# A change to a kernel

A Trainium2 kernel in raw Bass for eight cores. Each change is traced through the code before it is run; then its result is given, and at the end why.

## The inputs

From the reference program:

~~~python
kernel_name = 'mk_recurrent_d1_jaxref_1024_553e65'
def setup_inputs(seed: int = 0):
    np.random.seed(seed)
    _w = jnp.asarray
    def _L0_attn_setup():
        import jax, jax.numpy as jnp
        import numpy as np
        B, T, D = (4, 2048, 1024)
        H, DK = (8, 64)
        EPS = 1e-06
        def _xavier(key, shape):
            fan_in, fan_out = (shape[1], shape[0])
            lim = float(np.sqrt(6.0 / (fan_in + fan_out)))
            return jax.random.uniform(key, shape, jnp.float32, -lim, lim)
        def _phi(u):
            return jax.nn.elu(u) + 1.0
        key = jax.random.key(seed)
        ks = jax.random.split(key, 7)
        x = jax.random.normal(ks[0], (B, T, D), jnp.float32)
        W_Q = _xavier(ks[1], (H * DK, D))
        W_K = _xavier(ks[2], (H * DK, D))
        W_V = _xavier(ks[3], (H * DK, D))
        W_g_w = _xavier(ks[4], (H * DK, D))
        W_g_b = jax.random.normal(ks[5], (H * DK,), jnp.float32) * 0.02
        W_O = _xavier(ks[6], (D, H * DK))
        decay_log = jnp.zeros((H,), jnp.float32)
        return {'x': x, 'W_Q': W_Q, 'W_K': W_K, 'W_V': W_V, 'W_g_w': W_g_w, 'W_g_b': W_g_b, 'W_O': W_O, 'decay_log': decay_log}
    _L0_attn_in = _L0_attn_setup()
    def _L0_ffn_setup():
        import jax, jax.numpy as jnp
        import numpy as np
        import math
        BETA = 0.9
        THRESHOLD = 1.0
        NUM_STEPS = 5
        ALPHA = 2.0
        @jax.custom_vjp
        def spike_fn(u):
            return (u > 0).astype(u.dtype)
        def _spike_fwd(u):
            return (spike_fn(u), u)
        def _spike_bwd(u, g):
            s = jnp.pi / 2.0 * ALPHA * u
            return (g * (ALPHA / 2.0) / (1.0 + s * s),)
        spike_fn.defvjp(_spike_fwd, _spike_bwd)
        key = jax.random.key(seed)
        k1, k2, k3 = jax.random.split(key, 3)
        n_embd = 1024
        x = jax.random.normal(k1, (4, 2048, n_embd), dtype=jnp.float32)
        W_fc = jax.random.normal(k2, (4 * n_embd, n_embd), dtype=jnp.float32) / math.sqrt(n_embd)
        W_proj = jax.random.normal(k3, (n_embd, 4 * n_embd), dtype=jnp.float32) / math.sqrt(4 * n_embd)
        return {'x': x, 'W_fc': W_fc, 'W_proj': W_proj}
    _L0_ffn_in = _L0_ffn_setup()
    _d = {
        "L0_attn_x": _L0_attn_in["x"],
        "L0_attn_W_Q": _L0_attn_in["W_Q"],
        "L0_attn_W_K": _L0_attn_in["W_K"],
        "L0_attn_W_V": _L0_attn_in["W_V"],
        "L0_attn_W_g_w": _L0_attn_in["W_g_w"],
        "L0_attn_W_g_b": _L0_attn_in["W_g_b"],
        "L0_attn_W_O": _L0_attn_in["W_O"],
        "L0_attn_decay_log": _L0_attn_in["decay_log"],
        "L0_ffn_W_fc": _L0_ffn_in["W_fc"],
        "L0_ffn_W_proj": _L0_ffn_in["W_proj"],
    }
    _x0 = _d["L0_attn_x"]
    _d["L0_attn_x"] = jax.random.normal(jax.random.fold_in(jax.random.key(seed), 1), (8, 4096, 1024), dtype=_x0.dtype)
    del _x0
    return _d
~~~

## The kernel

This version passes the check below. Parts that the changes do not touch are left out, as marked.

~~~python
import numpy as np
import ml_dtypes
import concourse.bass as bass
import concourse.mybir as mybir
from concourse.bass_utils import run_bass_kernel_spmd
F32 = mybir.dt.float32
BF16 = mybir.dt.bfloat16
AF = mybir.ActivationFunctionType
ALU = mybir.AluOpType
P = 128
D = 1024
FH = 512
H = 8
DKH = 64
FF = 4096
CH = 128
SW = 4 * CH
NFT = FF // P
EPS_LN = 1e-5
EPS_AT = 1e-6
THS = [0.24419428096993973, 0.4639691338428854, 0.6861859295255306,
       0.9059607823984763, 1.0839784132255623]
def build_program(T):
    NCH = T // CH
    NS = NCH // 4
    NB = 8 * NS
    NG = 16 * NS
    assert T % SW == 0 and NS >= 2
    nc = bass.Bass("TRN2", target_bir_lowering=False)
    def din(name, shape, dt):
        return nc.dram_tensor(name, shape, dt, kind="ExternalInput").ap()
    x_d = din("x_tok", [NCH, P, D], F32)
    wq_d = din("wq", [P, 8 * FH], F32)
    wk_d = din("wk", [P, 8 * FH], F32)
    wv_d = din("wv", [P, 8 * FH], F32)
    wg_d = din("wg", [P, 8 * FH], F32)
    wo_d = din("wo", [P, 4 * D], F32)
    fc_d = din("fc", [P, 8 * FF], F32)
    pj_d = din("pj", [P, 32 * D], F32)
    cb_d = din("cb", [P, 4 * P], BF16)
    cf_d = din("cf", [P, 5], F32)
    cr_d = din("cr", [1, P + H], F32)
    out_d = nc.dram_tensor("out", [NCH, P, D], F32, kind="ExternalOutput").ap()
    xr_s = nc.dram_tensor("xr_s", [NS, P, 8 * SW], BF16, kind="Internal").ap()
    yb_s = nc.dram_tensor("yb_s", [NCH, P, FH], BF16, kind="Internal").ap()
    main = [nc.sbuf_base + (-nc.sbuf_base) % 64, nc.sbuf_usable_end]
    def sb(name, width, dt, region, parts=P):
        nb = (width * (4 if dt == F32 else 2) + 31) // 32 * 32
        off = region[0]
        region[0] += nb
        assert region[0] <= region[1], (name, region)
        return nc.alloc_sbuf_tensor_at(name, [parts, width], dt, offset=off)
    fc = sb("fc_sb", 8 * FF, BF16, main)
    def pj_region(lo, hi):
        return [a_pj + lo * D * 2, a_pj + hi * D * 2]
    a_pj = main[0]
    pj = sb("pj_sb", 32 * D, BF16, main)
# ... lines 58 to 60 left out
    wv = sb("wv_sb", 8 * FH, BF16, main)
    wg = sb("wg_sb", 8 * FH, BF16, main)
# ... lines 63 to 70 left out
    DMASK = sb("DMASK", H * P, BF16, main)
    GQF = sb("GQF", FH, BF16, main)
    dla = sb("dla", H, F32, main, parts=1)
    lgn = sb("lgn", H, F32, main, parts=1)
    NLGB = sb("NLGB", H, F32, main)
    NLGF = sb("NLGF", 4, F32, main)
    G128C = sb("G128C", 4, F32, main)
    KGC = sb("KGC", H, F32, main)
    MHALF = sb("MHALF", 1, F32, main)
    STATS = [sb(f"stats{i}", 8, F32, main) for i in range(4)]
    BN = [sb(f"bn{i}", 12, F32, main) for i in range(2)]
    DN = [sb(f"DN{i}", 8, F32, main) for i in range(2)]
    RC = [sb(f"RC{i}", 8, F32, main) for i in range(2)]
    XR = [None, None]
    XR[(NS + 1) % 2] = sb("XRA", 8 * SW, BF16, pj_region(8, 12))
    a_xb = pj_region(12, 16)
    XB = [sb(f"XB{i}", D, F32, a_wo if i < 2 else a_xb) for i in range(4)]
    a_xn = pj_region(16, 18)
    XN = [sb(f"XN{i}", D, BF16, a_xn) for i in range(2)]
    a_e = pj_region(18, 20)
    E = [sb(f"E{i}", FH, BF16, a_e) for i in range(4)]
# ... lines 92 to 94 left out
    QG = [sb(f"QG{i}", FH, BF16, a_vk) for i in range(2)]
    SB = sb("SB", 4 * 65, BF16, a_vk)
    SD = sb("SD", 4 * 65, F32, a_vk)
    XR[NS % 2] = XRF0 = sb("XRB", 8 * SW, BF16, pj_region(28, 32))
    a_t1, a_t2 = list(main), list(main)
    QF = [sb(f"QF{i}", 4 * SW, BF16, a_t1) for i in range(2)]
    KF = [sb(f"KF{i}", 4 * SW, BF16, a_t1) for i in range(2)]
    TH = [sb(f"TH{i}", 4 * SW, BF16, a_t1) for i in range(2)]
    AT = [sb(f"AT{i}", 2 * FH, BF16, a_t1) for i in range(2)]
    YN = [sb(f"YN{i}", FH, BF16, a_t1) for i in range(2)]
    YB = [sb(f"YB{i}", FH, BF16, a_t1) for i in range(2)]
    XRF1 = sb("XRF1", 8 * SW, BF16, a_t2)
    YBF = sb("YBF", 4 * SW, BF16, a_t2)
    AC = [sb(f"AC{i}", FH, BF16, a_t2) for i in range(2)]
    TG = [sb(f"TG{i}", FH, BF16, a_t2) for i in range(2)]
    GG = [sb(f"GG{i}", FH, BF16, a_t2) for i in range(2)]
    XO = [sb(f"XO{i}", FH, F32, a_t2) for i in range(3)]
    OT = [sb(f"OT{i}", FH, F32, a_t2) for i in range(3)]
    assert a_t2[0] <= a_t1[0]
    RL = [sb(f"RL{i}", FH, BF16, a_t1) for i in range(2)]
    HF = sb("HF", NFT * SW, BF16, a_q)
    bank = [nc.alloc_psum_tensor(f"pb{i}", [P, FH], F32)[:] for i in range(4)]
    two = [nc.alloc_psum_tensor(f"pb{i}", [P, 2 * FH], F32) for i in (4, 6)]
# ... lines 118 to 120 left out
    TB = bank[3].bitcast(BF16)
    sem = nc.alloc_semaphore
    d_cr, d_cf, d_cb = sem("d_cr"), sem("d_cf"), sem("d_cb")
    d_wq = [sem(f"d_wq{i}") for i in range(4)]
    d_wt = {n: [sem(f"d_{n}{i}") for i in range(2)] for n in ("wk", "wv", "wg", "wo")}
# ... lines 126 to 129 left out
    d_ys = [sem(f"d_ys{i}") for i in range(2)]
    d_xl, d_yl = sem("d_xl"), sem("d_yl")
    d_xo = [sem(f"d_xo{i}") for i in range(3)]
    d_out = [sem(f"d_out{i}") for i in range(3)]
    p_xt, p_kt, p_sc, p_ca, p_g, p_o, p_st, p_yt, p_lg = [
        sem("p_" + n) for n in ("xt", "kt", "sc", "ca", "g", "o", "st", "yt", "lg")]
    v_bn, v_xr, v_k2, v_at, v_qf, v_kf, v_dn, v_rc, v_yn, v_sb, v_yb, v_su, v_nl = [
        sem("v_" + n) for n in
        ("bn", "xr", "k2", "at", "qf", "kf", "dn", "rc", "yn", "sb", "yb", "su", "nl")]
    a_xn0, a_sum, a_sq, a_rl, a_ex, a_v, a_th, a_su, a_tb = [
        sem("a_" + n) for n in ("xn0", "sum", "sq", "rl", "ex", "v", "th", "su", "tb")]
    g_ve, g_rs, g_nm, g_mean, g_var, g_rstd, g_xn, g_qg, g_sd, g_su = [
        sem("g_" + n) for n in ("ve", "rs", "nm", "mean", "var", "rstd", "xn", "qg", "sd", "su")]
    p_fc, p_pj, p_wo = [sem("p_" + n) for n in ("fc", "pj", "wo")]
    a_rf, a_tg = [sem("a_" + n) for n in ("rf", "tg")]
    v_h, v_ac, v_gg, v_ot, v_end = [sem("v_" + n) for n in ("h", "ac", "gg", "ot", "end")]
    g_ot = sem("g_ot")
    def tok(b, c, n):
        return b[:].rearrange("p (a b) -> p a b", b=SW)[:, 0:n, c % 4 * CH:(c % 4 + 1) * CH]
    def tiles(ap, n, w=P):
        return ap[:, 0:n * w].rearrange("p (a b) -> p a b", b=w)
    KINDS = "qkvg"
    NE = 20
    GORDER = ([(0, kind, i) for kind in "qkv" for i in range(4)]
              + [(0, "g", 0), (0, "g", 1)] + [(1, "q", i) for i in range(4)]
              + [(0, "g", 2), (0, "g", 3)]
              + [(1, kind, i) for i in range(4) for kind in "kvg"]
              + [(s, kind, i) for s in range(2, NS) for i in range(4) for kind in KINDS])
    GBANK0 = (0, 1, 2, 4, 5, 6, 7, 0, 1, 2, 4, 5, 6, 4, 0, 1, 2, 7, 5, 6)
    GNUM = {key: n for n, key in enumerate(GORDER)}
    PORDER = [key for key in GORDER if key[1] in "qk"]
    PNUM = {key: n for n, key in enumerate(PORDER)}
    def gnum(s, kind, i):
        return GNUM[s, kind, i]
    def gbank(g):
        return GBANK0[g] if g < NE else (g - NE) % 3
    def gprev(g):
        for o in range(g - 1, -1, -1):
            if gbank(o) == gbank(g):
                return o
        return None
    def evac(g):
        s, kind, i = GORDER[g]
        return {"q": v_qf, "k": v_kf, "v": a_v, "g": a_th}[kind], 4 * s + i + 1
    def pnum(s, kind, i):
        return PNUM[s, kind, i]
    def pdone(n):
        s, kind, i = PORDER[n]
        return {"q": v_qf, "k": v_kf}[kind], 4 * s + i + 1
    def xn_ready(c):
        return (a_xn0, c + 1) if c < 8 else (g_xn, c - 7)
    def fbank(f):
        return bank[gbank(NG + f)]
    def out_rows(n, ap):
        return ap[n // 2][:, (n % 2) * FH:(n % 2 + 1) * FH]
    def pe_program(e):
        def xt(c):
            e.wait_ge(*xn_ready(c))
            for k in range(8):
                m = e.transpose(TB[:, k * P:(k + 1) * P], XN[c % 2][:, k * P:(k + 1) * P],
                                identb)
            m.then_inc(p_xt, 1)
        def bank_free(g):
            if gprev(g) is not None:
                e.wait_ge(*evac(gprev(g)))
        def qkg(s, kind, i, lo=0, hi=SW):
            g = gnum(s, kind, i)
            w = {"q": wq, "k": wk, "g": wg}[kind]
            for dk in range(8):
                m = e.matmul(bank[gbank(g)][:, lo:hi],
                             w[:, (i * 8 + dk) * P:(i * 8 + dk + 1) * P],
                             XR[s % 2][:, dk * SW + lo:dk * SW + hi],
                             start=dk == 0, stop=dk == 7)
            if hi == SW:
                m.then_inc(p_g, 1)
        def vgroup(s, i):
            g = gnum(s, "v", i)
            for dk in range(8):
                if s == 0 and i == 0 and dk % 4 == 0:
                    e.wait_ge(d_wt["wv"][dk // 4], 16)
                lo = dk * SW + i * CH
                m = e.matmul(bank[gbank(g)], XR[s % 2][:, lo:lo + CH],
                             wv[:, dk * FH:(dk + 1) * FH], start=dk == 0, stop=dk == 7)
            m.then_inc(p_g, 1)
        def ktr(c):
            kf = tok(KF[c // 4 % 2], c, 4)
            for k in range(4):
                m = e.transpose(TB[:, k * P:(k + 1) * P], kf[:, k, :], identb)
            m.then_inc(p_kt, 1)
        def scores(c):
            kf, qf = tok(KF[c // 4 % 2], c, 4), tok(QF[c // 4 % 2], c, 4)
            for p_ in range(4):
                for r_ in range(2):
                    q0, q1 = r_ * DKH, (r_ + 1) * DKH
                    m = e.matmul(bank[4 + r_][:, p_ * P:(p_ + 1) * P],
                                 kf[q0:q1, p_, :], qf[q0:q1, p_, :],
                                 start=True, stop=True, tile_position=(q0, 0))
            m.then_inc(p_sc, 1)
        def carried(c):
            for p_ in range(4):
                for r_ in range(2):
                    q0, q1 = r_ * DKH, (r_ + 1) * DKH
                    m = e.matmul(bank[6 + r_][:, p_ * 65:(p_ + 1) * 65],
                                 QG[c % 2][q0:q1, p_ * P:(p_ + 1) * P],
                                 SB[q0:q1, p_ * 65:(p_ + 1) * 65],
                                 start=p_ == 0, stop=False, tile_position=(q0, 0))
            m.then_inc(p_ca, 1)
        def outs(c):
            for p_ in range(4):
                for r_ in range(2):
                    h = 2 * p_ + r_
                    m = e.matmul(bank[6 + r_][:, p_ * 65:(p_ + 1) * 65],
                                 AT[c % 2][:, r_ * FH + p_ * P:r_ * FH + (p_ + 1) * P],
                                 V65[c % 8][:, h * 65:(h + 1) * 65], start=False,
                                 stop=p_ == 3)
            m.then_inc(p_o, 1)
        def state(c):
            for p_ in range(4):
                lo = p_ % 2 * 130
                m = e.matmul(bank[6 + p_ // 2][:, lo:lo + 130],
                             K2[c % 2][:, p_ * P:(p_ + 1) * P],
                             V65[c % 8][:, p_ * 130:(p_ + 1) * 130], start=True, stop=True)
            m.then_inc(p_st, 1)
        def ytr(c):
            for k in range(4):
                m = e.transpose(TB[:, k * P:(k + 1) * P], YN[c % 2][:, k * P:(k + 1) * P],
                                identb)
            m.then_inc(p_yt, 1)
        def fcs(f):
# ... lines 259 to 266 left out
            if s == 0 and ft % 2 == 0:
                e.wait_ge(d_fc[ft // 2], 16)
            for dk in range(8):
                m = e.matmul(fbank(f), fc[:, (ft * 8 + dk) * P:(ft * 8 + dk + 1) * P],
                             xr[:, dk * SW:(dk + 1) * SW], start=dk == 0, stop=dk == 7)
            m.then_inc(p_fc, 1)
        def pjs(n, lo=0, hi=NFT):
            s, t, d = n // 8, n % 8 // 2, n % 2
            if lo == 0:
                if n >= 3:
                    e.wait_ge(v_ac, 5 * (n - 3) + 5)
                elif n == 0:
                    e.wait_ge(v_yb, NCH)
                else:
                    e.wait_ge(v_at, NCH)
            for ft in range(lo, hi):
                if n % 8 == 0 and ft in (0, 16):
                    e.wait_ge(v_h, 32 * s + 16 + ft)
                if n == 0 and ft % 2 == 0:
                    e.wait_ge(d_pj[ft // 2], 16)
                m = e.matmul(bank[3 + n % 3],
                             HF[:, ft * SW + t * CH:ft * SW + (t + 1) * CH],
                             pj[:, ft * D + d * FH:ft * D + (d + 1) * FH],
                             start=ft == 0, stop=ft == NFT - 1)
            if hi == NFT:
                m.then_inc(p_pj, 1)
        def wom(n):
            s, t, d = n // 8, n % 8 // 2, n % 2
            if n == 0:
                e.wait_ge(d_wt["wo"][0], 16)
                e.wait_ge(d_wt["wo"][1], 16)
                e.wait_ge(v_sb, 2 * NCH + 1)
            if n % 8 == 0:
                e.wait_ge(d_yl, 16 * (s + 1))
            if n >= 2:
                e.wait_ge(v_ot, n - 1)
            for ft in range(4):
                lo = t * FH + ft * P
                m = e.matmul(bank[6 + n % 2], YBF[:, lo:lo + P],
                             wo[:, ft * D + d * FH:ft * D + (d + 1) * FH],
                             start=ft == 0, stop=ft == 3)
            m.then_inc(p_wo, 1)
        e.wait_ge(d_cb, 16)
        xt(0)
        e.wait_ge(v_xr, 1)
        xt(1)
        e.wait_ge(v_su, 3)
        e.matmul(bank[7][:, 0:H], onesr, lgn[:], start=True, stop=True).then_inc(p_lg, 1)
        e.wait_ge(v_xr, 2)
        for i in range(4):
# ... lines 317 to 324 left out
        for i in range(4):
            qkg(0, "q", i, 2 * CH, SW)
        for i in range(4):
            if i % 2 == 0:
                e.wait_ge(d_wt["wk"][i // 2], 16)
            if gnum(0, "k", i) == 6:
                e.wait_ge(v_nl, 1)
            bank_free(gnum(0, "k", i))
            qkg(0, "k", i)
        for i in range(4):
            bank_free(gnum(0, "v", i))
            vgroup(0, i)
        xt(4)
        e.wait_ge(v_xr, 5)
        xt(5)
        e.wait_ge(v_xr, 6)
        for j in range(4):
            bank_free(gnum(1, "q", j))
            qkg(1, "q", j, 0, 2 * CH)
        e.wait_ge(d_wt["wg"][0], 16)
        for i in range(2):
            bank_free(gnum(0, "g", i))
            qkg(0, "g", i)
        xt(6)
        e.wait_ge(v_xr, 7)
        xt(7)
        e.wait_ge(v_xr, 8)
        for j in range(4):
            qkg(1, "q", j, 2 * CH, SW)
        e.wait_ge(d_wt["wg"][1], 16)
        for i in range(2, 4):
            bank_free(gnum(0, "g", i))
            qkg(0, "g", i)
        for s in range(1, NS + 1):
            for i in range(4):
                ca, cx = 4 * (s - 1) + i, 4 * (s + 1) + i
                def group(kind):
                    if s < NS:
                        bank_free(gnum(s, kind, i))
                        if kind == "v":
                            vgroup(s, i)
                        else:
                            qkg(s, kind, i)
                    else:
                        fcs(4 * i + KINDS.index(kind))
                def nextx():
                    if cx < NCH:
                        e.wait_ge(v_k2, ca + 1)
                        xt(cx)
# ... lines 374 to 412 left out
        for s in range(NS):
# ... lines 414 to 416 left out
            if s == 0:
                wom(0)
                wom(1)
                pjs(0, 0, 28)
                pjs(1, 0, 28)
                pjs(0, 28)
                pjs(1, 28)
                for n in range(2, 8):
                    pjs(n)
                    wom(n)
            else:
                for n in range(8 * s, min(8 * s + 8, NB - 2)):
                    wom(n)
                    pjs(n)
        for n in (NB - 2, NB - 1):
            pjs(n)
        for n in (NB - 2, NB - 1):
            wom(n)
    def act_program(e):
        def xnorm0(c):
            if c >= 2:
                e.wait_ge(p_xt, c - 1)
            st = STATS[c % 4]
            e.activation(XN[c % 2][:], XB[c % 4][:], AF.Identity, scale=st[:, 4:5],
                         bias=st[:, 5:6])._wait_ge(g_nm, c + 1).then_inc(a_xn0, 1)
        def lnsum(c):
            e.wait_ge(d_xb[c % 4], 16 * (c // 4 + 1))
            e.wait_ge(p_xt, c - 1)
            e.activation(XN[c % 2][:], XB[c % 4][:], AF.Identity,
                         accum_out=STATS[c % 4][:, 0:1]).then_inc(a_sum, 1)
        def lnsq(c):
            e.wait_ge(a_sum, c - 7)
            e.wait_ge(g_mean, c - 7)
            st = STATS[c % 4]
            e.activation(XN[c % 2][:], XB[c % 4][:], AF.Square, bias=st[:, 1:2],
                         accum_out=st[:, 2:3]).then_inc(a_sq, 1)
        def phi(s, kind, i):
            n, g = pnum(s, kind, i), gnum(s, kind, i)
            ea, eb = E[2 * (n % 2)], E[2 * (n % 2) + 1]
            if n >= 2:
                e.wait_ge(a_ex, n - 1)
            e.activation(ea[:], bank[gbank(g)], AF.Relu, scale=-1.0
                         )._wait_ge(p_g, g + 1).then_inc(a_rl, 1)
            if n >= 2:
                e.wait_ge(*pdone(n - 2))
            e.activation(eb[:], ea[:], AF.Exp, scale=-1.0)._wait_ge(a_rl, n + 1
                                                                     ).then_inc(a_ex, 1)
        def vcopy(s, i):
            c, g = 4 * s + i, gnum(s, "v", i)
            if c >= 8:
                e.wait_ge(p_st, c - 7)
            else:
                e.wait_ge(v_sb, 1)
            v3 = V65[c % 8][:].rearrange("p (h w) -> p h w", w=65)[:, :, 0:DKH]
            e.activation(v3, tiles(bank[gbank(g)], H, DKH), AF.Copy
                         )._wait_ge(p_g, g + 1).then_inc(a_v, 1)
        def gate(s, i):
            g = gnum(s, "g", i)
            if s >= 2 and i == 0:
                e.wait_ge(v_yb, 4 * (s - 1))
            e.activation(TH[s % 2][:, i * SW:(i + 1) * SW], bank[gbank(g)], AF.Tanh,
                         scale=0.5, bias=bgh[:, i:i + 1]
                         )._wait_ge(p_g, g + 1).then_inc(a_th, 1)
        def relu(f):
            e.wait_ge(p_fc, f + 1)
            if f >= 2:
                e.wait_ge(v_h, f - 1)
            e.activation(RL[f % 2][:], fbank(f), AF.Relu).then_inc(a_rf, 1)
        def tanh(n):
            if n >= 2:
                e.wait_ge(v_gg, n - 1)
            e.activation(TG[n % 2][:], AC[n % 2][:], AF.Tanh, scale=0.1
                         )._wait_ge(v_ac, 5 * n + 5).then_inc(a_tg, 1)
        e.dma_start(out=cr[:], in_=cr_d).then_inc(d_cr, 16)
        e.dma_start(out=cf[:], in_=cf_d).then_inc(d_cf, 16)
        e.wait_ge(d_cr, 16)
        e.activation(dla[:], dls, AF.Abs).then_inc(a_su, 1)
        e.wait_ge(a_su, 1)
        e.activation(lgn[:], dla[:], AF.Exp, scale=-1.0).then_inc(a_su, 1)
        e.wait_ge(v_su, 1)
        e.activation(lgn[:], lgn[:], AF.Ln).then_inc(a_su, 1)
        for c in range(4):
            xnorm0(c)
        for kind in "qk":
            for i in range(4):
                phi(0, kind, i)
        e.wait_ge(v_su, 6)
        e.activation(G128C[:], NLGF[:], AF.Exp, scale=128.0).then_inc(a_tb, 1)
        for h in range(H):
            e.activation(KGC[:, h:h + 1], r127, AF.Exp, scale=NLGB[:, h:h + 1]
                         ).then_inc(a_tb, 1)
        vcopy(0, 0)
        for ft in range(4):
            e.activation(GQF[:, ft * P:(ft + 1) * P], r1t, AF.Exp, scale=NLGF[:, ft:ft + 1]
                         ).then_inc(a_tb, 1)
        vcopy(0, 1)
        xnorm0(4)
        vcopy(0, 2)
        for h in range(H):
            o = ((h % 2) * 4 + h // 2) * P
            e.activation(DMASK[:, o:o + P], tsc, AF.Exp, scale=NLGB[:, h:h + 1]
                         ).then_inc(a_tb, 1)
        vcopy(0, 3)
        for c in range(5, 8):
            xnorm0(c)
        gate(0, 0)
        gate(0, 1)
        if NCH > 8:
            lnsum(8)
            lnsq(8)
        for i in range(4):
            phi(1, "q", i)
        gate(0, 2)
        gate(0, 3)
        for s in range(1, NS):
            for i in range(4):
                cn = 4 * (s + 1) + i + 1
                if s > 1:
                    phi(s, "q", i)
                if cn < NCH and s > 1:
                    lnsum(cn)
                phi(s, "k", i)
                if cn < NCH and s == 1:
                    lnsum(cn)
                if cn < NCH:
                    lnsq(cn)
                vcopy(s, i)
                gate(s, i)
        for s in range(NS):
            for f in range(32 * s, 32 * s + 32):
                relu(f)
                if s and f % 32 == 4:
                    tanh(8 * s - 1)
            for n in range(8 * s, 8 * s + 7):
                tanh(n)
        tanh(NB - 1)
    def dve_program(e):
        def bn(c):
            e.wait_ge(d_xb[c % 4], 16 * (c // 4 + 1))
            if c >= 2:
                e.wait_ge(v_bn, 3 * (c - 2) + 3)
            for h in range(2):
                e.bn_stats(out=BN[c % 2][:, 6 * h:6 * h + 6],
                           in_=XB[c % 4][:, h * FH:(h + 1) * FH]).then_inc(v_bn, 1)
            e.bn_aggr(out=STATS[c % 4][:, 1:3],
                      in_=BN[c % 2][:].rearrange("p (h w) -> p h w", w=6)
                      )._wait_ge(v_bn, 3 * c + 2).then_inc(v_bn, 1)
        def xrcopy(c):
            s = c // 4
            if s >= 2 and c % 4 == 0:
                e.wait_ge(d_xs[s % 2], 16 * (s // 2))
            e.tensor_copy(out=tok(XR[s % 2], c, 8), in_=tiles(TB, 8)
                          )._wait_ge(p_xt, c + 1).then_inc(v_xr, 1)
        def phi(s, kind, i):
            n = pnum(s, kind, i)
            dst = {"q": QF, "k": KF}[kind][s % 2]
            if kind == "q" and i == 0 and s >= 2:
                e.wait_ge(g_qg, 4 * (s - 1))
            e.scalar_tensor_tensor(
                out=dst[:, i * SW:(i + 1) * SW], in0=bank[gbank(gnum(s, kind, i))],
                scalar=0.0, in1=E[2 * (n % 2) + 1][:], op0=ALU.max, op1=ALU.add
                )._wait_ge(a_ex, n + 1).then_inc(pdone(n)[0], 1)
        def k2(c):
            e.tensor_tensor(out=tiles(K2[c % 2], H, DKH), in0=tiles(TB, H, DKH),
                            in1=KGC[:].unsqueeze(2).to_broadcast([P, H, DKH]), op=ALU.mult
                            )._wait_ge(p_kt, c + 1).then_inc(v_k2, 1)
        def att(c):
            e.tensor_tensor(out=AT[c % 2][:], in0=two[0][:], in1=DMASK[:], op=ALU.mult
                            )._wait_ge(p_sc, c + 1).then_inc(v_at, 1)
        def norm(c):
            dn, rc = DN[c % 2][:], RC[c % 2][:]
            e.tensor_scalar_add(out=dn.rearrange("p (r w) -> p r w", r=2).unsqueeze(3),
                                in0=outs8[:, :, :, 64:65], scalar1=2.0 * EPS_AT
                                )._wait_ge(p_o, c + 1).then_inc(v_dn, 1)
            e.reciprocal(out=rc, in_=dn)._wait_ge(v_dn, c + 1).then_inc(v_rc, 1)
            e.tensor_tensor(
                out=YN[c % 2][:].rearrange("p (w r e) -> p r w e", r=2, e=DKH),
                in0=outs8[:, :, :, 0:DKH],
                in1=rc.rearrange("p (r w) -> p r w", r=2).unsqueeze(3).to_broadcast(
                    [P, 2, 4, DKH]), op=ALU.mult)._wait_ge(v_rc, c + 1).then_inc(v_yn, 1)
        def quads(ap):
            return ap.rearrange("p (b j x) -> p b j x", b=2, x=65)
        def sbd(c):
            e.wait_ge(g_sd, c + 1)
            for r_ in range(2):
                q0, q1 = r_ * DKH, (r_ + 1) * DKH
                new = two[1][q0:q1, :].rearrange("p (b x) -> p b x", b=2)[
                    :, :, 0:260].rearrange("p b (j x) -> p b j x", x=130)[
                    :, :, :, r_ * 65:(r_ + 1) * 65]
                e.tensor_tensor(out=quads(SB[q0:q1, :]), in0=new, in1=quads(SD[q0:q1, :]),
                                op=ALU.add)._wait_ge(p_st, c + 1).then_inc(v_sb, 1)
        def ybm(c):
            if c >= 2:
                e.wait_ge(d_ys[c % 2], 16 * (c // 2))
            if c % 4 == 0:
                e.wait_ge(a_th, c + 4)
            e.scalar_tensor_tensor(out=tiles(YB[c % 2], 4), in0=tok(TH[c // 4 % 2], c, 4),
                                   scalar=1.0, in1=tiles(TB, 4), op0=ALU.add, op1=ALU.mult
                                   )._wait_ge(p_yt, c + 1).then_inc(v_yb, 1)
        def hmul(f):
            s, ft = f // 32, f % 32
            if ft == 0:
                if s:
                    e.wait_ge(p_pj, 8 * s)
                else:
                    e.wait_ge(p_g, NG)
            e.tensor_tensor(out=HF[:, ft * SW:(ft + 1) * SW], in0=RL[f % 2][:],
                            in1=fbank(f), op=ALU.mult)._wait_ge(a_rf, f + 1
                                                                ).then_inc(v_h, 1)
        def count(n, k):
            y, ac = bank[3 + n % 3], AC[n % 2]
            if k == 0:
                if n >= 2:
                    e.wait_ge(a_tg, n - 1)
                    e.wait_ge(v_gg, n - 1)
                e.tensor_scalar(out=ac[:], in0=y, scalar1=THS[0], scalar2=1.0,
                                op0=ALU.is_gt, op1=ALU.mult)._wait_ge(p_pj, n + 1
                                                                      ).then_inc(v_ac, 1)
            else:
                e.scalar_tensor_tensor(out=ac[:], in0=y, scalar=THS[k], in1=ac[:],
                                       op0=ALU.is_gt, op1=ALU.add
                                       )._wait_ge(v_ac, 5 * n + k).then_inc(v_ac, 1)
        def gg(n):
            if n >= 2:
                e.wait_ge(v_ot, n - 1)
            e.scalar_tensor_tensor(out=GG[n % 2][:], in0=TG[n % 2][:], scalar=1.0,
                                   in1=AC[n % 2][:], op0=ALU.add, op1=ALU.mult
                                   )._wait_ge(a_tg, n + 1).then_inc(v_gg, 1)
        def ot(n):
            e.wait_ge(v_gg, n + 1)
            if n >= 3:
                e.wait_ge(d_out[n % 3], 16 * (n // 3))
            e.scalar_tensor_tensor(out=OT[n % 3][:], in0=bank[6 + n % 2], scalar=0.1,
                                   in1=GG[n % 2][:], op0=ALU.mult, op1=ALU.mult
                                   )._wait_ge(p_wo, n + 1).then_inc(v_ot, 1)
        e.wait_ge(a_su, 2)
        e.tensor_scalar_add(out=lgn[:], in0=lgn[:], scalar1=1.0).then_inc(v_su, 1)
# ... lines 654 to 658 left out
        e.wait_ge(a_su, 3)
        e.tensor_tensor(out=lgn[:], in0=lgn[:], in1=dla[:], op=ALU.add).then_inc(v_su, 1)
        xrcopy(0)
        bn(2)
# ... lines 663 to 665 left out
        e.wait_ge(p_lg, 1)
        e.tensor_scalar_mul(out=NLGB[:], in0=bank[7][:, 0:H], scalar1=-1.0).then_inc(v_nl, 1)
        xrcopy(3)
        e.wait_ge(v_nl, 1)
        for r_ in range(2):
# ... lines 671 to 676 left out
        for v in V65:
            e.memset(tiles(v, H, 65)[:, :, 64:65], 2.0)
        e.memset(SB[:], 0.0).then_inc(v_sb, 1)
        for kind in "qk":
            for i in range(4):
                phi(0, kind, i)
        bn(4)
        bn(5)
        bn(6)
        xrcopy(4)
        xrcopy(5)
        bn(7)
        e.wait_ge(a_tb, 21)
        e.tensor_tensor(out=tiles(DMASK, H), in0=tiles(DMASK, H),
                        in1=zmask.unsqueeze(1).to_broadcast([P, H, P]), op=ALU.mult
                        ).then_inc(v_su, 1)
        xrcopy(6)
        xrcopy(7)
        for i in range(4):
            phi(1, "q", i)
        e.wait_ge(v_su, 7)
        for s in range(1, NS + 1):
            for i in range(4):
                ca, cx = 4 * (s - 1) + i, 4 * (s + 1) + i
# ... lines 701 to 704 left out
                elif s > 1:
                    phi(s, "q", i)
                if cx < NCH and s > 1:
                    xrcopy(cx)
                if s < NS:
                    phi(s, "k", i)
# ... lines 711 to 723 left out
        for s in range(NS):
            for f in range(32 * s, 32 * s + 32):
                if s:
                    i = f % 32
                    if i < 5:
                        count(8 * s - 1, i)
                    hmul(f)
                    if i == 6:
                        gg(8 * s - 1)
                    if i == 7:
                        ot(8 * s - 1)
            for n in range(8 * s, 8 * s + 7):
                for k in range(5):
                    count(n, k)
                gg(n)
                if n < NB - 2:
                    ot(n)
        for k in range(5):
            count(NB - 1, k)
        ot(NB - 2)
        gg(NB - 1)
        ot(NB - 1)
        e.wait_ge(d_xo[(NB - 1) % 3], 16 * ((NB - 1) // 3 + 1))
        e.tensor_tensor(out=OT[(NB - 1) % 3][:], in0=OT[(NB - 1) % 3][:],
                        in1=XO[(NB - 1) % 3][:], op=ALU.add)._wait_ge(v_ot, NB
                                                                      ).then_inc(v_end, 1)
    def pool_program(e):
        def scale_bias(c):
            st = STATS[c % 4]
            e.tensor_scalar(out=st[:, 3:4], in0=st[:, 2:3], scalar1=1.0, scalar2=EPS_LN,
                            op0=ALU.mult, op1=ALU.add)._wait_ge(v_bn, 3 * c + 3
                                                                ).then_inc(g_ve, 1)
            e.tensor_tensor(out=st[:, 4:5], in0=st[:, 3:4], in1=MHALF[:], op=ALU.pow
                            )._wait_ge(g_ve, c + 1).then_inc(g_rs, 1)
            e.tensor_scalar(out=st[:, 5:6], in0=st[:, 1:2], scalar1=st[:, 4:5],
                            scalar2=-1.0, op0=ALU.mult, op1=ALU.mult
                            )._wait_ge(g_rs, c + 1).then_inc(g_nm, 1)
        def stats_mean(c):
            st = STATS[c % 4]
            e.tensor_scalar(out=st[:, 1:2], in0=st[:, 0:1], scalar1=-1.0 / D, scalar2=0.0,
                            op0=ALU.mult, op1=ALU.add)._wait_ge(a_sum, c - 7
                                                                ).then_inc(g_mean, 1)
        def xnorm(c):
            st = STATS[c % 4]
            e.tensor_scalar(out=st[:, 3:4], in0=st[:, 2:3], scalar1=1.0 / D, scalar2=EPS_LN,
                            op0=ALU.mult, op1=ALU.add)._wait_ge(a_sq, c - 7
                                                                ).then_inc(g_var, 1)
            e.tensor_tensor(out=st[:, 4:5], in0=st[:, 3:4], in1=MHALF[:], op=ALU.pow
                            )._wait_ge(g_var, c - 7).then_inc(g_rstd, 1)
            e.tensor_scalar(out=XN[c % 2][:], in0=XB[c % 4][:], scalar1=st[:, 1:2],
                            scalar2=st[:, 4:5], op0=ALU.add, op1=ALU.mult
                            )._wait_ge(g_rstd, c - 7).then_inc(g_xn, 1)
        def qgm(c):
            if c % 4 == 0:
                e.wait_ge(v_qf, c + 4)
            if c >= 2:
                e.wait_ge(p_ca, c - 1)
            e.tensor_tensor(out=tiles(QG[c % 2], 4), in0=tok(QF[c // 4 % 2], c, 4),
                            in1=tiles(GQF, 4), op=ALU.mult).then_inc(g_qg, 1)
        def sdm(c):
            e.tensor_tensor(out=tiles(SD, 4, 65), in0=tiles(SB, 4, 65),
                            in1=G128C[:].unsqueeze(2).to_broadcast([P, 4, 65]), op=ALU.mult
                            )._wait_ge(v_sb, 2 * c + 1).then_inc(g_sd, 1)
        def wload(buf, src, lo, hi, s):
            e.dma_start(out=buf[:, lo:hi], in_=src[:, lo:hi]).then_inc(s, 16)
        def fload(n):
            if n < 16:
                wload(fc, fc_d, n * 2 * D, (n + 1) * 2 * D, d_fc[n])
            else:
                wload(pj, pj_d, (n - 16) * 2 * D, (n - 15) * 2 * D, d_pj[n - 16])
        e.memset(MHALF[:], -0.5).then_inc(g_su, 1)
        e.wait_ge(g_su, 1)
        e.wait_ge(d_xb[0], 16)
        for i in range(2):
            wload(wq, wq_d, i * D, (i + 1) * D, d_wq[i])
        scale_bias(0)
        scale_bias(1)
        for i in range(2, 4):
            wload(wq, wq_d, i * D, (i + 1) * D, d_wq[i])
        for i in range(2):
            wload(wk, wk_d, i * 2048, (i + 1) * 2048, d_wt["wk"][i])
            scale_bias(2 + i)
        for i in range(2):
            wload(wv, wv_d, i * 2048, (i + 1) * 2048, d_wt["wv"][i])
        scale_bias(4)
        scale_bias(5)
        for i in range(2):
            wload(wg, wg_d, i * 2048, (i + 1) * 2048, d_wt["wg"][i])
        scale_bias(6)
        scale_bias(7)
        e.wait_ge(a_tb, 21)
        qgm(0)
        if NCH > 8:
            stats_mean(8)
            xnorm(8)
        npiece = 0
        for s in range(1, NS):
            for i in range(4):
                ca, cn = 4 * (s - 1) + i, 4 * (s + 1) + i + 1
                sdm(ca)
                if npiece < 20:
# ... lines 825 to 827 left out
                if cn < NCH:
                    stats_mean(cn)
                    xnorm(cn)
        for n in range(npiece, 20):
            fload(n)
# ... lines 833 to 856 left out
        for n in range(NB - 1):
            e.wait_ge(d_xo[n % 3], 16 * (n // 3 + 1))
            e.tensor_tensor(out=OT[n % 3][:], in0=OT[n % 3][:], in1=XO[n % 3][:],
                            op=ALU.add)._wait_ge(v_ot, n + 1).then_inc(g_ot, 1)
    def sp_program(e):
        def xload(c):
            if c >= 4:
                e.wait_ge(*xn_ready(c - 4))
            e.dma_start(out=XB[c % 4][:], in_=x_d[c]).then_inc(d_xb[c % 4], 16)
        def xstore(s):
            e.wait_ge(v_xr, 4 * s + 4)
            e.dma_start(out=xr_s[s], in_=XR[s % 2][:]).then_inc(d_xs[s % 2], 16)
        def ystore(c):
            e.wait_ge(v_yb, c + 1)
            e.dma_start(out=yb_s[c], in_=YB[c % 2][:]).then_inc(d_ys[c % 2], 16)
        def xrload(s):
            if s >= 2:
                e.wait_ge(p_fc, 32 * s)
            e.wait_ge(d_xs[s % 2], 16 * (s // 2 + 1))
            e.dma_start(out=(XRF1 if s else XRF0)[:], in_=xr_s[s]).then_inc(d_xl, 16)
        def yload(s):
            if s:
                e.wait_ge(p_wo, 8 * s)
            for i in range(2):
                e.wait_ge(d_ys[i], 16 * (2 * s + 2))
            e.dma_start(out=YBF[:].rearrange("p (c x) -> p c x", x=FH),
                        in_=yb_s[4 * s:4 * s + 4].rearrange("c p x -> p c x")
                        ).then_inc(d_yl, 16)
        def xoload(n):
            if n >= 3:
                e.wait_ge(g_ot, n - 2)
            e.dma_start(out=XO[n % 3][:], in_=out_rows(n, x_d)).then_inc(d_xo[n % 3], 16)
        def store(n):
            if n == NB - 1:
                e.wait_ge(v_end, 1)
            else:
                e.wait_ge(g_ot, n + 1)
            e.dma_start(out=out_rows(n, out_d), in_=OT[n % 3][:]
                        ).then_inc(d_out[n % 3], 16)
        e.dma_start(out=cb[:], in_=cb_d).then_inc(d_cb, 16)
        for c in range(4):
            xload(c)
        e.wait_ge(d_wt["wv"][1], 16)
        for c in range(4, 8):
            xload(c)
        e.wait_ge(d_wt["wg"][1], 16)
        for c in range(8, min(12, NCH)):
            xload(c)
        xstore(0)
        xstore(1)
        for s in range(1, NS + 1):
            for i in range(4):
# ... lines 909 to 921 left out
        yload(0)
        for n in range(3):
            xoload(n)
        for s in range(NS):
            if s + 1 < NS and s:
                xrload(s + 1)
            for n in range(8 * s, 8 * s + 8):
                store(n)
                if n + 3 < NB:
                    xoload(n + 3)
                if n % 8 == 6 and s + 1 < NS:
                    yload(s + 1)
        for i in range(3):
            e.wait_ge(d_out[i], 16 * ((NB - i + 2) // 3))
    with nc.Block() as blk:
        @blk.sync
        def _(e):
            sp_program(e)
        @blk.gpsimd
        def _(e):
            pool_program(e)
        @blk.vector
        def _(e):
            dve_program(e)
        @blk.scalar
        def _(e):
            act_program(e)
        @blk.tensor
        def _(e):
            pe_program(e)
    return nc
def _prep_host(inputs, T):
    nch = T // CH
    x = np.ascontiguousarray(inputs["L0_attn_x"])
    B = x.shape[0]
    def by_ft(w):
        f, d = w.shape
        a = np.asarray(w, np.float32).reshape(f // P, P, d // P, P)
        return np.ascontiguousarray(a.transpose(3, 0, 2, 1).reshape(P, -1))
    def by_row(w):
        a = np.asarray(w, np.float32).T
        d, f = a.shape
        return np.ascontiguousarray(a.reshape(d // P, P, f).transpose(1, 0, 2).reshape(P, -1))
# ... lines 965 to 986 left out
def kernel(**inputs):
    T = inputs["L0_attn_x"].shape[1]
    B = inputs["L0_attn_x"].shape[0]
    nc = build_program(T)
    in_maps = _prep_host(inputs, T)
    res = run_bass_kernel_spmd(nc, in_maps, core_ids=list(range(B)))
    out = np.stack([res.results[b]["out"].reshape(T, D) for b in range(B)], axis=0)
    return out.astype(np.float32)
~~~

## The check

Each version is built for the chip and then run in the instruction-level simulator with its race detector on. The run must end, and the outputs must be finite and agree with the reference within bounds. A version can fail by a data race, a semaphore race, a deadlock, NaN or inf, wrong values, a read of memory that it has not written, or a refusal by the build. The simulator fills memory that was never written with NaN and refuses most reads of bytes that still belong to an earlier tile.

## Change 1, to the kernel above

~~~diff
--- before.py
+++ after.py
@@ -25,6 +25,7 @@
     NS = NCH // 4
     NB = 8 * NS
     NG = 16 * NS
+    NX0 = min(9, NCH)
     assert T % SW == 0 and NS >= 2
     nc = bass.Bass("TRN2", target_bir_lowering=False)
     def din(name, shape, dt):
@@ -144,18 +145,24 @@
     a_rf, a_tg = [sem("a_" + n) for n in ("rf", "tg")]
     v_h, v_ac, v_gg, v_ot, v_end = [sem("v_" + n) for n in ("h", "ac", "gg", "ot", "end")]
     g_ot = sem("g_ot")
+    p_pl, v_cl, a_tl, v_gl, v_ol, d_ol = [
+        sem(n) for n in ("p_pl", "v_cl", "a_tl", "v_gl", "v_ol", "d_ol")]
+    NL, HW = NB - 1, FH // 2
+    def lbank(h):
+        return bank[(3 + NL % 3, 0)[h]]
+    def lhalf(ap, h):
+        return ap[:, h * HW:(h + 1) * HW]
     def tok(b, c, n):
         return b[:].rearrange("p (a b) -> p a b", b=SW)[:, 0:n, c % 4 * CH:(c % 4 + 1) * CH]
     def tiles(ap, n, w=P):
         return ap[:, 0:n * w].rearrange("p (a b) -> p a b", b=w)
     KINDS = "qkvg"
     NE = 20
-    GORDER = ([(0, kind, i) for kind in "qkv" for i in range(4)]
-              + [(0, "g", 0), (0, "g", 1)] + [(1, "q", i) for i in range(4)]
-              + [(0, "g", 2), (0, "g", 3)]
+    GORDER = ([(0, kind, i) for kind in KINDS for i in range(4)]
+              + [(1, "q", i) for i in range(4)]
               + [(1, kind, i) for i in range(4) for kind in "kvg"]
               + [(s, kind, i) for s in range(2, NS) for i in range(4) for kind in KINDS])
-    GBANK0 = (0, 1, 2, 4, 5, 6, 7, 0, 1, 2, 4, 5, 6, 4, 0, 1, 2, 7, 5, 6)
+    GBANK0 = (0, 1, 2, 4, 5, 6, 7, 0, 1, 2, 4, 5, 6, 4, 5, 6, 0, 1, 2, 7)
     GNUM = {key: n for n, key in enumerate(GORDER)}
     PORDER = [key for key in GORDER if key[1] in "qk"]
     PNUM = {key: n for n, key in enumerate(PORDER)}
@@ -177,7 +184,7 @@
         s, kind, i = PORDER[n]
         return {"q": v_qf, "k": v_kf}[kind], 4 * s + i + 1
     def xn_ready(c):
-        return (a_xn0, c + 1) if c < 8 else (g_xn, c - 7)
+        return (a_xn0, c + 1) if c < NX0 else (g_xn, c - NX0 + 1)
     def fbank(f):
         return bank[gbank(NG + f)]
     def out_rows(n, ap):
@@ -290,6 +297,14 @@
                              start=ft == 0, stop=ft == NFT - 1)
             if hi == NFT:
                 m.then_inc(p_pj, 1)
+        def pjl(h):
+            if h == 0:
+                e.wait_ge(v_ac, 5 * (NL - 3) + 5)
+            for ft in range(NFT):
+                m = e.matmul(lbank(h)[:, 0:HW], HF[:, ft * SW + 3 * CH:ft * SW + 4 * CH],
+                             pj[:, ft * D + FH + h * HW:ft * D + FH + (h + 1) * HW],
+                             start=ft == 0, stop=ft == NFT - 1)
+            m.then_inc(p_pl, 1)
         def wom(n):
             s, t, d = n // 8, n % 8 // 2, n % 2
             if n == 0:
@@ -334,6 +349,11 @@
         for i in range(4):
             bank_free(gnum(0, "v", i))
             vgroup(0, i)
+        for i in range(4):
+            if i % 2 == 0:
+                e.wait_ge(d_wt["wg"][i // 2], 16)
+            bank_free(gnum(0, "g", i))
+            qkg(0, "g", i)
         xt(4)
         e.wait_ge(v_xr, 5)
         xt(5)
@@ -341,20 +361,12 @@
         for j in range(4):
             bank_free(gnum(1, "q", j))
             qkg(1, "q", j, 0, 2 * CH)
-        e.wait_ge(d_wt["wg"][0], 16)
-        for i in range(2):
-            bank_free(gnum(0, "g", i))
-            qkg(0, "g", i)
         xt(6)
         e.wait_ge(v_xr, 7)
         xt(7)
         e.wait_ge(v_xr, 8)
         for j in range(4):
             qkg(1, "q", j, 2 * CH, SW)
-        e.wait_ge(d_wt["wg"][1], 16)
-        for i in range(2, 4):
-            bank_free(gnum(0, "g", i))
-            qkg(0, "g", i)
         for s in range(1, NS + 1):
             for i in range(4):
                 ca, cx = 4 * (s - 1) + i, 4 * (s + 1) + i
@@ -425,13 +437,12 @@
                     pjs(n)
                     wom(n)
             else:
-                for n in range(8 * s, min(8 * s + 8, NB - 2)):
+                for n in range(8 * s, min(8 * s + 8, NL)):
                     wom(n)
                     pjs(n)
-        for n in (NB - 2, NB - 1):
-            pjs(n)
-        for n in (NB - 2, NB - 1):
-            wom(n)
+        for h in range(2):
+            pjl(h)
+        wom(NL)
     def act_program(e):
         def xnorm0(c):
             if c >= 2:
@@ -445,8 +456,8 @@
             e.activation(XN[c % 2][:], XB[c % 4][:], AF.Identity,
                          accum_out=STATS[c % 4][:, 0:1]).then_inc(a_sum, 1)
         def lnsq(c):
-            e.wait_ge(a_sum, c - 7)
-            e.wait_ge(g_mean, c - 7)
+            e.wait_ge(a_sum, c - NX0 + 1)
+            e.wait_ge(g_mean, c - NX0 + 1)
             st = STATS[c % 4]
             e.activation(XN[c % 2][:], XB[c % 4][:], AF.Square, bias=st[:, 1:2],
                          accum_out=st[:, 2:3]).then_inc(a_sq, 1)
@@ -510,24 +521,26 @@
             e.activation(GQF[:, ft * P:(ft + 1) * P], r1t, AF.Exp, scale=NLGF[:, ft:ft + 1]
                          ).then_inc(a_tb, 1)
         vcopy(0, 1)
-        xnorm0(4)
         vcopy(0, 2)
         for h in range(H):
             o = ((h % 2) * 4 + h // 2) * P
             e.activation(DMASK[:, o:o + P], tsc, AF.Exp, scale=NLGB[:, h:h + 1]
                          ).then_inc(a_tb, 1)
         vcopy(0, 3)
-        for c in range(5, 8):
-            xnorm0(c)
         gate(0, 0)
+        xnorm0(4)
         gate(0, 1)
-        if NCH > 8:
-            lnsum(8)
-            lnsq(8)
-        for i in range(4):
-            phi(1, "q", i)
+        xnorm0(5)
         gate(0, 2)
+        xnorm0(6)
         gate(0, 3)
+        xnorm0(7)
+        phi(1, "q", 0)
+        phi(1, "q", 1)
+        if NX0 > 8:
+            xnorm0(8)
+        phi(1, "q", 2)
+        phi(1, "q", 3)
         for s in range(1, NS):
             for i in range(4):
                 cn = 4 * (s + 1) + i + 1
@@ -549,7 +562,10 @@
                     tanh(8 * s - 1)
             for n in range(8 * s, 8 * s + 7):
                 tanh(n)
-        tanh(NB - 1)
+        e.wait_ge(v_gg, NL - 1)
+        for h in range(2):
+            e.activation(lhalf(TG[NL % 2], h), lhalf(AC[NL % 2], h), AF.Tanh, scale=0.1
+                         )._wait_ge(v_cl, 5 * h + 5).then_inc(a_tl, 1)
     def dve_program(e):
         def bn(c):
             e.wait_ge(d_xb[c % 4], 16 * (c // 4 + 1))
@@ -680,18 +696,16 @@
         for kind in "qk":
             for i in range(4):
                 phi(0, kind, i)
-        bn(4)
-        bn(5)
-        bn(6)
-        xrcopy(4)
-        xrcopy(5)
-        bn(7)
         e.wait_ge(a_tb, 21)
         e.tensor_tensor(out=tiles(DMASK, H), in0=tiles(DMASK, H),
                         in1=zmask.unsqueeze(1).to_broadcast([P, H, P]), op=ALU.mult
                         ).then_inc(v_su, 1)
-        xrcopy(6)
-        xrcopy(7)
+        for c in range(4, 8):
+            bn(c)
+        for c in range(4, 8):
+            xrcopy(c)
+        if NX0 > 8:
+            bn(8)
         for i in range(4):
             phi(1, "q", i)
         e.wait_ge(v_su, 7)
@@ -736,17 +750,27 @@
                 for k in range(5):
                     count(n, k)
                 gg(n)
-                if n < NB - 2:
-                    ot(n)
-        for k in range(5):
-            count(NB - 1, k)
-        ot(NB - 2)
-        gg(NB - 1)
-        ot(NB - 1)
-        e.wait_ge(d_xo[(NB - 1) % 3], 16 * ((NB - 1) // 3 + 1))
-        e.tensor_tensor(out=OT[(NB - 1) % 3][:], in0=OT[(NB - 1) % 3][:],
-                        in1=XO[(NB - 1) % 3][:], op=ALU.add)._wait_ge(v_ot, NB
-                                                                      ).then_inc(v_end, 1)
+                ot(n)
+        e.wait_ge(d_out[NL % 3], 16 * (NL // 3))
+        e.wait_ge(d_xo[NL % 3], 16 * (NL // 3 + 1))
+        for h in range(2):
+            y, ac = lbank(h)[:, 0:HW], lhalf(AC[NL % 2], h)
+            e.tensor_scalar(out=ac, in0=y, scalar1=THS[0], scalar2=1.0, op0=ALU.is_gt,
+                            op1=ALU.mult)._wait_ge(p_pl, h + 1).then_inc(v_cl, 1)
+            for k in range(1, 5):
+                e.scalar_tensor_tensor(out=ac, in0=y, scalar=THS[k], in1=ac, op0=ALU.is_gt,
+                                       op1=ALU.add)._wait_ge(v_cl, 5 * h + k).then_inc(v_cl, 1)
+        e.wait_ge(p_wo, NB)
+        for h in range(2):
+            ac, gh, oh = [lhalf(b, h) for b in (AC[NL % 2], GG[NL % 2], OT[NL % 3])]
+            e.scalar_tensor_tensor(out=gh, in0=lhalf(TG[NL % 2], h), scalar=1.0, in1=ac,
+                                   op0=ALU.add, op1=ALU.mult
+                                   )._wait_ge(a_tl, h + 1).then_inc(v_gl, 1)
+            e.scalar_tensor_tensor(out=oh, in0=lhalf(bank[6 + NL % 2], h), scalar=0.1, in1=gh,
+                                   op0=ALU.mult, op1=ALU.mult
+                                   )._wait_ge(v_gl, h + 1).then_inc(v_ol, 1)
+            e.tensor_tensor(out=oh, in0=oh, in1=lhalf(XO[NL % 3], h), op=ALU.add
+                            )._wait_ge(v_ol, h + 1).then_inc(v_end, 1)
     def pool_program(e):
         def scale_bias(c):
             st = STATS[c % 4]
@@ -769,10 +793,10 @@
                             op0=ALU.mult, op1=ALU.add)._wait_ge(a_sq, c - 7
                                                                 ).then_inc(g_var, 1)
             e.tensor_tensor(out=st[:, 4:5], in0=st[:, 3:4], in1=MHALF[:], op=ALU.pow
-                            )._wait_ge(g_var, c - 7).then_inc(g_rstd, 1)
+                            )._wait_ge(g_var, c - NX0 + 1).then_inc(g_rstd, 1)
             e.tensor_scalar(out=XN[c % 2][:], in0=XB[c % 4][:], scalar1=st[:, 1:2],
                             scalar2=st[:, 4:5], op0=ALU.add, op1=ALU.mult
-                            )._wait_ge(g_rstd, c - 7).then_inc(g_xn, 1)
+                            )._wait_ge(g_rstd, c - NX0 + 1).then_inc(g_xn, 1)
         def qgm(c):
             if c % 4 == 0:
                 e.wait_ge(v_qf, c + 4)
@@ -803,19 +827,13 @@
         for i in range(2):
             wload(wk, wk_d, i * 2048, (i + 1) * 2048, d_wt["wk"][i])
             scale_bias(2 + i)
-        for i in range(2):
-            wload(wv, wv_d, i * 2048, (i + 1) * 2048, d_wt["wv"][i])
-        scale_bias(4)
-        scale_bias(5)
-        for i in range(2):
-            wload(wg, wg_d, i * 2048, (i + 1) * 2048, d_wt["wg"][i])
-        scale_bias(6)
-        scale_bias(7)
+        for name, buf, src in (("wv", wv, wv_d), ("wg", wg, wg_d)):
+            for i in range(2):
+                wload(buf, src, i * 2048, (i + 1) * 2048, d_wt[name][i])
+        for c in range(4, NX0):
+            scale_bias(c)
         e.wait_ge(a_tb, 21)
         qgm(0)
-        if NCH > 8:
-            stats_mean(8)
-            xnorm(8)
         npiece = 0
         for s in range(1, NS):
             for i in range(4):
@@ -887,19 +905,15 @@
                 e.wait_ge(g_ot, n - 2)
             e.dma_start(out=XO[n % 3][:], in_=out_rows(n, x_d)).then_inc(d_xo[n % 3], 16)
         def store(n):
-            if n == NB - 1:
-                e.wait_ge(v_end, 1)
-            else:
-                e.wait_ge(g_ot, n + 1)
+            e.wait_ge(g_ot, n + 1)
             e.dma_start(out=out_rows(n, out_d), in_=OT[n % 3][:]
                         ).then_inc(d_out[n % 3], 16)
         e.dma_start(out=cb[:], in_=cb_d).then_inc(d_cb, 16)
         for c in range(4):
             xload(c)
-        e.wait_ge(d_wt["wv"][1], 16)
+        e.wait_ge(d_wt["wg"][0], 16)
         for c in range(4, 8):
             xload(c)
-        e.wait_ge(d_wt["wg"][1], 16)
         for c in range(8, min(12, NCH)):
             xload(c)
         xstore(0)
@@ -925,14 +939,19 @@
         for s in range(NS):
             if s + 1 < NS and s:
                 xrload(s + 1)
-            for n in range(8 * s, 8 * s + 8):
+            for n in range(8 * s, min(8 * s + 8, NL)):
                 store(n)
                 if n + 3 < NB:
                     xoload(n + 3)
                 if n % 8 == 6 and s + 1 < NS:
                     yload(s + 1)
+        for h in range(2):
+            e.wait_ge(v_end, h + 1)
+            e.dma_start(out=lhalf(out_rows(NL, out_d), h), in_=lhalf(OT[NL % 3], h)
+                        ).then_inc(d_ol, 16)
         for i in range(3):
-            e.wait_ge(d_out[i], 16 * ((NB - i + 2) // 3))
+            e.wait_ge(d_out[i], 16 * ((NL - i + 2) // 3))
+        e.wait_ge(d_ol, 32)
     with nc.Block() as blk:
         @blk.sync
         def _(e):
~~~

### Trace

1. The hunks in order.
 - `NX0 = min(9, NCH)` is added.
 - New semaphores `p_pl, v_cl, a_tl, v_gl, v_ol, d_ol`, `NL`, `HW`, `lbank`, `lhalf`.
 - `GORDER`/`GBANK0` reordered: the four gate groups of s=0 now stand before the q groups of s=1.
 - `xn_ready` switches from 8 to `NX0`, with `c - NX0 + 1` on `g_xn`.
 - PE: `pjl` added; gate groups moved before `xt(4)`; the tail is two half-width projections, then `wom(NL)`.
 - ACT: `lnsq` thresholds become `c - NX0 + 1`; `lnsum(8)`/`lnsq(8)` replaced by `xnorm0(8)`; `xnorm0(4..7)` interleaved with gates; halved last tanh.
 - DVE: the DMASK product moves before `bn(4)`; `bn(8)` added; halved tail.
 - Pool: in `xnorm`, the waits on `g_var` and `g_rstd` become `c - NX0 + 1`; the wv/wg loads come first; `scale_bias(8)` replaces `stats_mean(8)`/`xnorm(8)`.
 - SP: the wait on wg piece 0 replaces two waits; the last output is stored in two halves on `d_ol`.

2. Sizes. The input has T = 4096, so NCH = 32, NS = 8, NB = 64, NG = 128, NX0 = 9, NL = 63, HW = 256. The guard `if NX0 > 8` is true in each engine that uses it.

3. Banks of the first 20 groups. Order: q0-3 are 0-3, k are 4-7, v are 8-11, g are 12-15, q of s=1 are 16-19. Banks for 12-19: 6, 4, 5, 6, 0, 1, 2, 7. Predecessors: 12 follows 5 (k1), 13 follows 10 (v2), 14 follows 11 (v3), 15 follows 12 (g0), 16 follows 7, 17 follows 8, 18 follows 9, 19 follows 6. `bank_free` takes each from `gprev`, so the evacuation waits move with the order. Could group 15 wait for a gate that itself waits on PE? `gate(0, 0)` needs `p_g` 13, which group 12 gives first. No cycle.

4. The start with x chunks 4 to 7. PE reaches `xt(4)` after all gate groups; it needs `a_xn0` 5. ACT runs `gate(0, 0)`, then `xnorm0(4)` with `g_nm` 5. Pool's `scale_bias(4)` needs `v_bn` 15, from DVE's `bn(4)`, which now stands behind `e.wait_ge(a_tb, 21)`. ACT's table increments are 1 + 8 + 4 + 8 = 21, all before `gate(0, 0)`, so that wait is met. `bn(4)` needs `d_xb[0]` at 32; SP's `xload(4)` needs `d_wt["wg"][0]` at 16 and `a_xn0` 1; Pool issues the wg loads before `scale_bias(4)`. `bn(7)` needs `xload(7)`, whose own wait is `a_xn0` 4, behind the same wg wait. `xrcopy(4)` comes after `bn(7)`, and nothing `bn(7)` needs comes from it. This stretch runs through.

5. Chunk 8 by the new path. `xload(8)` waits `a_xn0` 5, so XB0 and STATS0 are free of `xnorm0(4)`. `bn(8)` waits `d_xb[0]` 48, and writes `STATS[0][:, 1:3]` after that. `scale_bias(8)` waits `v_bn` 27, which is 9 chunks of 3. `xnorm0(8)` waits `p_xt` 7 and `g_nm` 9. ACT places it after `phi(1, "q", 1)`, which needs `p_g` 18; PE gives that after `xt(7)` and `v_xr` 8. DVE orders `xrcopy(7)`, `bn(8)`, `phi(1, "q", 0)`, so `pdone` for ACT's third phi arrives. `a_xn0` ends at 9 and `xn_ready(8)` is `(a_xn0, 9)`. Chunk 8 is normalised.

6. The counters of the later chunks. `lnsum(8)` was the first increment of `a_sum`; with it gone, `lnsum(9)` makes `a_sum` 1. The same holds for `a_sq`, `g_mean`, `g_var`, `g_rstd` and `g_xn`. Which waits were shifted? `lnsq` now has `e.wait_ge(a_sum, c - NX0 + 1)` and `e.wait_ge(g_mean, c - NX0 + 1)`, which for c = 9 are 1 and 1. `xnorm` has `g_var` and `g_rstd` shifted. Its first instruction stands as a context line, `_wait_ge(a_sq, c - 7`, so it asks for 2 at c = 9. `stats_mean` is in no hunk and keeps `_wait_ge(a_sum, c - 7`, which asks for 2 at c = 9. Can a second `a_sum` increment arrive before `stats_mean(9)` must act?

7. Running s = 1, i = 0 by hand. `cn = 4 * (s + 1) + i + 1` = 9 on both ACT and Pool.
 - ACT: `phi(1, "k", 0)`, then `lnsum(9)` (s == 1 branch), giving `a_sum` = 1, then `lnsq(9)`, which passes `a_sum` 1 and waits for `g_mean` 1.
 - Pool: `sdm(0)`, then `stats_mean(9)`, which waits for `a_sum` 2. It is the only instruction that increments `g_mean`.
 - The next `lnsum` is `lnsum(10)` at i = 1, behind `lnsq(9)`, `vcopy(1, 0)` and `gate(1, 0)` in ACT's program. The Trainium skill's page on PSUM states that the ScalarE and GpSimdE queues are strict FIFO, so it cannot pass the blocked `lnsq(9)`.
 So ACT waits for `g_mean`, Pool waits for `a_sum`, and each needs the other. Pieces left out of Pool (825 to 827) sit between `sdm` and `if cn < NCH` and are in a program whose `a_sum` increments are ACT's; the printed ACT loop is complete, and no other printed line raises `a_sum`.

8. Does the stop come from something unseen earlier? PE, DVE and SP can run a little further, but the v and gate evacuations of s = 1 depend on ACT, so the kernel cannot end. Even past this point, `xnorm(9)` would ask `a_sq` 2 with one `lnsq` done: a second blocked count of the same kind.

9. Races in the part that does execute. The bank 4 to 7 handover from the gates and q of s = 1 to `scores`/`carried` lies in left-out lines (374 to 412) and is not judged. STATS and XB reuse for chunk 8 is closed by `xload(8)`'s wait on `a_xn0` 5. The DMASK product waits for all 21 table writes. E buffers keep their waits in `phi`.

10. The tail, briefly. `lbank` is bank 3 and bank 0. `pjl(0)` waits `v_ac` 305, the end of `count(60)`, the last reader of bank 3. Bank 0's last fc reader is covered by the `v_h` wait of 256 in `pjs(56)`. GG1 is overwritten after `p_wo` 64, and `wom(63)` waited `v_ot` 62, so `ot(61)` has read it. AC1 is rewritten after `ot(62)`'s wait of `v_gg` 63. OT0 waits `d_out[0]` 336, which is 21 stores (n = 0 to 60). The two final stores add 32 to `d_ol` and only the total is waited for. The tail holds, but is never reached.

11. Weighing. The halved tail and the reordered start close on their own waits. The shift by one in the counters was carried into `lnsq` and part of `xnorm` but not into `stats_mean` nor `xnorm`'s `a_sq` wait. With NX0 = 9 the wait in `stats_mean(9)` for `a_sum` 2 cannot be met on any schedule, because `lnsum(10)` stands behind `lnsq(9)`. Forecast: the run stops for ever with ACT and Pool waiting on each other at s = 1, i = 0.

Verdict before the run: it deadlocks (chance of passing: 3 in 100).

### Result

The version deadlocked.

~~~text
DeadlockException: Deadlock detected!
simulate(): machine quiescent with 15 timeline(s) still parked — deadlock:
  Core 0: PL waits for ACT, ACT waits for PL.
  Core 0: PL is stuck at I-636 (TensorScalarPtr, kernel.py:787): a_sum (Sem186) is 1 and must be >= 2. ACT I-2648 (Activation, kernel.py:456) would add 1, but comes 11 instructions after I-2637, where ACT is stuck; 21 more instructions would add to it.
  Core 0: ACT is stuck at I-2637 (E
~~~

## Trying a fix

Steps 6 and 7 found it: Pool's I-636 on line 787 is `stats_mean(9)`, asking `a_sum` 2 where `lnsum(9)` has given 1; the cut ACT entry I-2637 agrees with `lnsq(9)`. Both remaining `c - 7` counts, on `a_sum` and on step 8's `a_sq`, must become `c - NX0 + 1`.

~~~diff
--- before.py
+++ after.py
@@ -786,10 +786,10 @@
             st = STATS[c % 4]
             e.tensor_scalar(out=st[:, 1:2], in0=st[:, 0:1], scalar1=-1.0 / D, scalar2=0.0,
-                            op0=ALU.mult, op1=ALU.add)._wait_ge(a_sum, c - 7
+                            op0=ALU.mult, op1=ALU.add)._wait_ge(a_sum, c - NX0 + 1
                                                                 ).then_inc(g_mean, 1)
         def xnorm(c):
             st = STATS[c % 4]
             e.tensor_scalar(out=st[:, 3:4], in0=st[:, 2:3], scalar1=1.0 / D, scalar2=EPS_LN,
-                            op0=ALU.mult, op1=ALU.add)._wait_ge(a_sq, c - 7
+                            op0=ALU.mult, op1=ALU.add)._wait_ge(a_sq, c - NX0 + 1
                                                                 ).then_inc(g_var, 1)
             e.tensor_tensor(out=st[:, 4:5], in0=st[:, 3:4], in1=MHALF[:], op=ALU.pow
~~~

For c = 9 both waits ask for 1, which `lnsum(9)` and `lnsq(9)` give, and each later chunk adds one. The `p_st` wait in `vcopy` keeps `c - 7`, since it counts the eight V65 buffers. The remaining risk is a left-out line that names an old total of `g_xn`, now 23 instead of 24, or a bank handover in the left-out PE lines. The printed start and tail close, so a pass is likely. Chance of passing: 86 in 100.

The patched version passed the check.

The pass confirms that the two shifted counts end the stop and that the halved tail and the new start close in the simulator; the patched version was not run on a chip. No run tested the `a_sq` line alone, but the arithmetic requires it. The patch cures the fault: it adds no wait, gives up no overlap and keeps all of change 1. The feared `g_xn` total and bank handover did not show. No further printed place needs mending.

## Why change 1 failed

The rule comes from the code: a wait must ask for a count that its producers reach without the waiter. Before the change, `lnsum(8)` and `lnsq(8)` gave the first increments, so `c - 7` was right. On a chip (not run) the failing version would hang as well; the Trainium skill's page on hangs lists unsatisfiable semaphore waits among the causes.

The trace in hindsight. Step 7 decided it, on step 6's count, and both hold. Step 8's second fault, `a_sq` 2 at `xnorm(9)`, follows from the same arithmetic; the patched version changes both waits, so no run shows it apart.

Recounted and holding: bank predecessors of groups 12 to 19, the 21 table increments, `v_bn` 27, `v_ac` 305, `v_h` 256, and 336 from 21 stores. Step 9 leaves lines 374 to 412 unjudged and step 7 notes 825 to 827; the patched version, which differs from the failing one only in the two waits, settles for the simulator the doubts about the start and the tail.

To carry over. When a change moves the first item of a counted stream, so that its semaphores count from a new origin, list every wait on each of those semaphores on every engine, context lines and untouched functions included, and recompute the threshold at the new first item.
